# A change to a kernel

A Trainium2 kernel in raw Bass. Each change is traced through the code before it is run; then its result is given, and at the end why.

## The inputs

From the reference program:

~~~python
kernel_name = 'mk_xattn_ffn_d2_seqx_r8_b511b6'
~~~

The reference program's inputs, by name, type and shape:

~~~text
x: float32 [4, 256, 128]
ctx_1024: float32 [4, 512, 128]
mask_BxSxS2_bf1: bool [4, 256, 512]
mask_Bx1xSxS2_ik1: int32 [4, 1, 256, 512]
L0_xattn_Wq: float32 [128, 128]
L0_xattn_Wkv: float32 [128, 256]
L0_xattn_Wo: float32 [128, 128]
L0_ffn_W_r: float32 [128, 128]
L0_ffn_W_k: float32 [128, 128]
L0_ffn_W_v: float32 [128, 128]
L0_ffn_mu_r: float32 [128]
L0_ffn_mu_k: float32 [128]
L1_xattn_wQ_w: float32 [128, 128]
L1_xattn_wQ_b: float32 [128]
L1_xattn_wK_w: float32 [128, 128]
L1_xattn_wK_b: float32 [128]
L1_xattn_wV_w: float32 [128, 128]
L1_xattn_wV_b: float32 [128]
L1_xattn_wO_w: float32 [128, 128]
L1_xattn_wO_b: float32 [128]
L1_ffn_router_w: float32 [8, 128]
L1_ffn_gate_w: float32 [8, 352, 128]
L1_ffn_up_w: float32 [8, 352, 128]
L1_ffn_down_w: float32 [8, 128, 352]
~~~

## The kernel

This version passes the check below. Parts that the changes do not touch are left out, as marked.

~~~python
import concourse.bass as bass
from concourse import mybir
from contextlib import ExitStack
F32 = mybir.dt.float32
BF16 = mybir.dt.bfloat16
I32 = mybir.dt.int32
U32 = mybir.dt.uint32
ALU = mybir.AluOpType
ACT = mybir.ActivationFunctionType
AX_X = mybir.AxisListType.X
P = 128
B, SQ, SK, D = 4, 256, 512, 128
QT, KT = SQ // P, SK // P
TILES = B * QT
TOK = B * SQ
H0, D0 = 2, 64
H1, D1 = 16, 8
SPLIT = 3
ROWS = SPLIT * SPLIT * D1
GH = 4
GROUPS = H1 // GH
UNITS = B * GROUPS
MROWS = 2 * GH
R = MROWS + ROWS
E, I = 8, 352
ITILES = [(0, 128), (128, 128), (256, 96)]
HALF = P // 2
PHASE_BATCHES = (range(B // 2), range(B // 2, B))
PHASE_TOK = tuple(SQ * len(bs) for bs in PHASE_BATCHES)
PHASE_STEPS = tuple((E + (n - E) // HALF + 1) // 2 for n in PHASE_TOK)
PHASE_AT = (0, PHASE_STEPS[0])
STEPS = sum(PHASE_STEPS)
BIN_HALVES = tuple(n // HALF for n in PHASE_TOK)
BINS_ROWS = tuple(HALF * (E * n + 2 * k - n) for n, k in zip(BIN_HALVES, PHASE_STEPS))
EXPERT = 2 * I + 3 * D
STAGES = 7
STAGES_SOONER = 3
BIG = float(2 ** 32)
EPS = 1e-5
VW = D1 + 1
ROW = 2 * D + 1
NO_TOKEN = 1 << 20
YBUFS = 8
W_SIZES = [("Wq0", 128), ("Wk0", 128), ("Wv0", 128), ("Wo0", 256), ("Wr", 128), ("Wk", 128), ("Wv", 128),
           ("wQ", 128), ("wK", 128), ("wV", 128), ("wO", 128), ("router", E), ("mu_r", 1), ("mu_k", 1),
           ("bQ", 1), ("bK", 1), ("bV", 128), ("bO", 128)]
W_FIRST = 3 * 128
C_SIZES = [("ident", 128), ("tri", 128), ("rank8", QT * E), ("floor8", QT * E), ("thresholds", E * BIN_HALVES[0]), ("upto", 64), ("bins", QT * E),
           ("ids", TILES), ("row0", PHASE_STEPS[0]), ("slot_tile", 2 * PHASE_STEPS[0] * E)]
C_FIRST = 128
def columns(sizes):
    at, out = 0, {}
    for name, n in sizes:
        out[name] = (at, at + n)
        at += n
    return out, at
WCOL, WTOT = columns(W_SIZES)
CCOL, CTOT = columns(C_SIZES)
N0 = B * H0 * QT
SLOTS = N0 + 2
PLACE = {name: "A" for name in ("lnT", "q", "PV", "l2T", "rr", "vv", "l3T", "wO", "nT", "lg")}
PLACE |= {name: "M" for name in ("k0_", "wo", "kk", "fm", "oT", "pos", "Q")}
PLACE |= {name: "T" for name in ("v0_", "K", "V")}
MOVED = {}
AHEAD = 2
EARLY_AT = {"Q": 13, "parts": 13, "n0": -7, "q": -5, "k0_": -5, "PV": 5, "kk": 9, "wo": 6, "s2": 6, "n2": 7, "fm": 8, "n3": 12, "l2T": 8}
LATE_AT = {"k2": 9, "V": 4, "l3T": 12, "s0": -8, "rr": 9, "lnT": -6, "v0_": 2, "vv": 11, "s3": 11, "K": 3}
def beside0(offsets, extra):
    out = {u: list(extra.get(u, ())) for u in range(SLOTS)}
    for name, at in offsets.items():
        for b in range(AHEAD if at < 0 else 0, B):
            if 0 <= 4 * b + at < SLOTS:
                out[4 * b + at].append((name, b))
    return out
# ... lines 75 to 77 left out
FIRST_Q = {15: (0, 4), 16: (4, 8), 17: (8, 12)}
LEAD = 6
BINS_FILLED_AT = {(2, 0): 0, (8, 0): 1}
# ... lines 81 to 94 left out
ROWS_TURNED_AT, GATES_AT = (15, 0), (15, 1)
LAST_TURN = (0, 0)
BESIDE2 = {(0, 1): [("oT", 3)], (0, 3): [("wO", 3), ("s4", 3)], (1, 0): [("n4", 3)], (1, 3): [("nT", 3)], (2, 0): [("lg", 3), ("hot", 3)],
           (2, 3): [("pos", 3)], (3, 0): [("tabA", 1)], (3, 3): [("tabB", 1)]}
ROWS_IN_BESIDE = {(13, 2): 0, (13, 3): 1, (14, 1): 2, (14, 2): 3, (14, 3): 4, (15, 0): 5, (15, 2): 6, (15, 3): 7}
ROWS_IN_AT = {3: (8,), 4: (9,), 5: (10, 11), 6: (12,), 7: (13,), 8: (14,), 9: (15,)}
def experts_parts():
    return [(s, part) for s in range(-2, STEPS + 1) for part in range(4)]
def biased(u, j):
    return j == 2 or j == 3 and u < UNITS - 1
def phase_of(b):
    return b // len(PHASE_BATCHES[0])
def scores_at(u):
    return (u + 4, u + 5) if u % 2 == 0 and u + 4 < N0 else ()
# ... lines 109 to 134 left out
def placed(jobs):
    used, out = {}, {}
    for name, at in jobs:
        out[name] = (at, used.get(at, 0))
        used[at] = used.get(at, 0) + 1
    return out, used
JOBS, JOBS_AT = placed(jobs_in_order())
def norms_in_order():
    out = [("s0", 0), ("s0", 1)]
    for u in range(SLOTS):
        out += [n for n in EARLY0[u] + LATE0[u] if n[0] in ("s0", "s2", "s3")]
    for w in range(UNITS):
        for j in range(GH):
            out += [n for n in BESIDE1.get((w, j), []) if n[0] in ("s2", "s3", "s4")]
    return out + [n for at in experts_parts() for n in BESIDE2.get(at, []) if n[0] == "s4"]
NORM = {name: k + 1 for k, name in enumerate(norms_in_order())}
SCALED_BY_POOL = {("n3", 2), ("n2", 3), ("n3", 3), ("n4", 0), ("n4", 1), ("n4", 2)}
NORM_OF = {"n0": "s0", "n2": "s2", "n3": "s3", "n4": "s4"}
def build(nc, x_d, ctxT_d, m0_d, m1_d, m1k_d, w_d, moe_d, c_d, sel_d, out_d):
    scrK = nc.dram_tensor("k_parts_dram", (B, SPLIT, P, SK), BF16, kind="Internal").ap()
    scrQ = nc.dram_tensor("q_parts_dram", (B, SPLIT, P, SQ), BF16, kind="Internal").ap()
    bins_d = [nc.dram_tensor(f"binned{ph}_dram", (n, ROW), F32, kind="Internal").ap() for ph, n in enumerate(BINS_ROWS)]
    with ExitStack() as ctx:
        def sb(name, shape, dt=F32):
            return ctx.enter_context(nc.sbuf_tensor(name, shape, dt))[:]
        def sem(name):
            return ctx.enter_context(nc.semaphore(name))
        ps = ctx.enter_context(nc.psum_tensor("banks", [P, 8, 512], F32))[:]
        PLACES = {f"S{k}": ps[:, k, :] for k in range(4)} | {f"T{k}": ps[:, 4 + k, :] for k in range(2)}
        PLACES |= {"A": ps[:, 6, :], "M": ps[:, 7, :]}
        k_raw = sb("k_region", [P, 16384])
        q_raw = sb("q_region", [P, 8192])
        p_raw = sb("p_region", [P, 8192])
        c_raw = sb("ctx_region", [P, 2048])
        m0b = sb("mask0_bias", [P, TILES * SK], BF16)
        m1b = sb("mask1_bias", [P, TILES, SK], BF16)
        m1kb = sb("mask1_bias_by_key", [P, B, 6, SQ], BF16)
        v1 = sb("values1", [P, B * KT, H1, VW])
        junk = sb("scores_unused", [P, 2, SK], BF16)
        row = sb("token_rows", [P, TILES, ROW])
        lnT = sb("normed_T", [P, TOK])
        w = sb("weights", [P, WTOT])
        cst = sb("constants", [P, CTOT])
        identB = sb("ident_bf", [P, P], BF16)
# ... lines 179 to 201 left out
        def W(name):
            return w[:, WCOL[name][0]:WCOL[name][1]]
        def C(name):
            return cst[:, CCOL[name][0]:CCOL[name][1]]
        def x(t):
            return row[:, t, D:2 * D]
        def ln(t):
            return row[:, t, 0:D]
# ... lines 210 to 213 left out
        m0u = q_raw[:, 1024:2048].bitcast(m0_d.dtype)
# ... lines 215 to 219 left out
        m1ki = k_raw[:, 12288:16384].bitcast(I32).rearrange("p (b t k) -> p b t k", b=B, t=KT)
# ... lines 221 to 237 left out
        hotB = rt[:, 320:352].bitcast(BF16)
        slot_u = rt[:, 640:648].bitcast(U32)
        experts = [rt[0:1, c:c + 2 * n].bitcast(I32) for c, n in zip((848, 868), PHASE_STEPS)]
        row_at = rt[:, 976:976 + STEPS].bitcast(U32)
        x_in = [sem(f"x_in{b}") for b in range(B)]
        ident_in, w0_in, w_in, c_in = sem("ident_in"), sem("w0_in"), sem("w_in"), sem("c_in")
        ctx_in = [sem(f"ctx_in{b}") for b in range(B)]
        m0_in = [sem(f"m0_in{b}") for b in range(B)]
        m1_in, m1k_in = sem("m1_in"), sem("m1k_in")
        full = {k: sem(f"place_full_{k}") for k in PLACES}
        free = {k: sem(f"place_free_{k}") for k in PLACES}
        const_bf, tri_set, ones_set, mix_done, row0_set = sem("const_bf"), sem("tri_set"), sem("ones_set"), sem("mix_done"), sem("row0_set")
        ln0_done, ln2_done, ln3_done, ln4_done = sem("ln0_done"), sem("ln2_done"), sem("ln3_done"), sem("ln4_done")
        dve_step = sem("dve_step")
        half_set, var_ready, rstd_ready = sem("half_set"), sem("var_ready"), sem("rstd_ready")
        m0_conv, m1_conv, m1k_conv = sem("m0_conv"), sem("m1_conv"), sem("m1k_conv")
        m1k_straight = [sem(f"m1k_straight{b}") for b in range(B)]
        bias_set = sem("bias_set")
        exp0 = sem("exp0")
        k_part, k_split, k_wr = sem("k_part"), sem("k_split"), sem("k_wr")
        q_split, q_wr = sem("q_split"), sem("q_wr")
        k_in = [sem(f"k_in{b}") for b in range(B)]
        q_in = [sem(f"q_in{b}") for b in range(B)]
        kact_done = sem("kact_done")
        xb_done = sem("xb_done")
        vones = sem("values_ones")
        nm_hi, rd_done = sem("neg_max1_high"), sem("inv_sum1_done")
        sq_ready, sq_used = sem("score_q_ready"), sem("score_q_used")
        negmax1, max_rows = sem("negmax1"), sem("max_rows")
        st_ready, exp1 = sem("score_k_ready"), sem("exp1")
# ... lines 268 to 279 left out
        def bank(job):
            return PLACES[JOBS[job][0]]
        def half(job):
            return bank(job)[:, 0:SQ]
        def claim(eng, job):
            k, before = JOBS[job]
            if before:
                eng.wait_ge(free[k], before)
        def arrived(eng, job):
            k, before = JOBS[job]
            eng.wait_ge(full[k], before + 1)
        def filled(ins, job):
            ins.then_inc(full[JOBS[job][0]], 1)
        def emptied(ins, job):
            ins.then_inc(free[JOBS[job][0]], 1)
        def copied(eng, job):
            k, before = JOBS[job]
            eng.wait_ge(free[k], before + 1)
        def pipeline(step, first=-2, end=STEPS + 1):
            for s in range(first, end):
                step(s, s % 2, lambda n: 0 <= n < STEPS)
        @block.sync
        def _(sp):
            def rows_of(b):
                return x_d.rearrange("(t p) c -> p t c", p=P)[:, QT * b:QT * (b + 1), :]
            def context(b):
                sp.dma_start(c_raw[:, b * SK:(b + 1) * SK], ctxT_d[:, b * SK:(b + 1) * SK]).then_inc(ctx_in[b], 16)
            sp.dma_start(row[:, 0:QT, D:2 * D], rows_of(0)).then_inc(x_in[0], 16)
            sp.dma_start(ident, c_d[:, 0:C_FIRST]).then_inc(ident_in, 16)
            sp.dma_start(w[:, 0:W_FIRST], w_d[:, 0:W_FIRST]).then_inc(w0_in, 16)
            context(0)
            for b in range(1, B):
                sp.dma_start(row[:, QT * b:QT * (b + 1), D:2 * D], rows_of(b)).then_inc(x_in[b], 16)
            context(1)
            sp.dma_start(w[:, W_FIRST:], w_d[:, W_FIRST:]).then_inc(w_in, 16)
            sp.dma_start(cst[:, C_FIRST:], c_d[:, C_FIRST:]).then_inc(c_in, 16)
            context(2)
            context(3)
            sp.dma_start(m1ki, m1k_d).then_inc(m1k_in, 16)
            sp.dma_start(m1i, m1_d).then_inc(m1_in, 16)
            def keys_out(b):
                sp.wait_ge(k_split, b + 1)
                sp.dma_start(scrK[b].rearrange("i p n -> p i n"), k_parts[:, b % 2, :, :]).then_inc(k_wr, 16)
            def keys_back(b):
                sp.wait_ge(k_wr, 16 * (b + 1))
                sp.dma_start(k_raw[0:MROWS, b * 4096:(b + 1) * 4096].rearrange("p (u n) -> p u n", u=GROUPS),
                             sel_d[0:MROWS, :].unsqueeze(1).broadcast_to([MROWS, GROUPS, GH * SK // 2])).then_inc(k_in[b], 16)
                sp.dma_start(kst[MROWS:R, b * H1 * SK:(b + 1) * H1 * SK],
                             scrK[b].rearrange("i (d h) n -> (i d) (h n)", h=H1).unsqueeze(1)
                             .broadcast_to([SPLIT * D1, SPLIT, H1 * SK])).then_inc(k_in[b], 16)
            def queries_out(b):
                sp.dma_start(q_raw[0:MROWS, b * 2048:(b + 1) * 2048].rearrange("p (u n) -> p u n", u=2),
                             sel_d[MROWS:2 * MROWS, :].unsqueeze(1).broadcast_to([MROWS, 2, 1024])).then_inc(q_in[b], 16)
                sp.wait_ge(q_split, b + 1)
                sp.dma_start(scrQ[b].rearrange("j p n -> p j n"), q_parts).then_inc(q_wr, 16)
                sp.wait_ge(q_wr, 16 * (b + 1))
                for i in range(SPLIT):
                    at = MROWS + i * SPLIT * D1
                    sp.dma_start(qst[at:at + SPLIT * D1, b * H1 * SQ:(b + 1) * H1 * SQ],
                                 scrQ[b].rearrange("j (d h) n -> d j (h n)", h=H1)).then_inc(q_in[b], 16)
            def masks_straight(b):
                sp.wait_ge(m1k_conv, b + 1)
                for half in range(2):
                    r, o = 64 * half, 64 * (half ^ 1)
                    sp.dma_start(m1kb[o:o + 64, b, KT:, :], m1kb[r:r + 64, b, 0:2, :]).then_inc(m1k_straight[b], 16)
            keys_out(0)
            keys_back(0)
            keys_out(1)
            keys_back(1)
            keys_out(2)
            masks_straight(0)
            masks_straight(1)
            arrived(sp, f"S{N0 - 1}")
            sp.wait_ge(m0_conv, TILES - QT)
            queries_out(0)
            keys_out(3)
            sp.wait_ge(m1_conv, B)
            masks_straight(2)
            masks_straight(3)
            keys_back(2)
            arrived(sp, f"PV{B - 1}")
            queries_out(1)
            sp.wait_ge(m1k_conv, B)
            keys_back(3)
            queries_out(2)
            queries_out(3)
            sp.wait_ge(st_ready, 2 * GROUPS * GH)
            sp.dma_start(moe_w[:, 0:7 * EXPERT], moe_d[:, 0:7 * EXPERT]).then_inc(moe_w_in, 16)
            sp.wait_ge(st_ready, 3 * GROUPS * GH)
            sp.dma_start(moe_w[:, 7 * EXPERT:], moe_d[:, 7 * EXPERT:]).then_inc(moe_w_in, 16)
            second = {}
            def whose(ph, steps):
                lo = PHASE_STEPS[ph] + steps[0] - PHASE_AT[ph]
                _, r = nc.values_load_multi_w_load_instructions(experts[ph][:, lo:lo + len(steps)], engines=[sp.engine], min_val=0,
                                                                max_val=E - 1,
                                                                skip_runtime_bounds_check_because="the table is clamped to it")
                for k, s in enumerate(steps):
                    second[s] = r[k]
            def weights_in(s):
                if s >= STAGES:
                    sp.wait_ge(y_ready, s - STAGES + 1)
                sp.dma_start(stage[:, s % STAGES, :], moe_d[:, bass.ds(second[s] * EXPERT, EXPERT)]).then_inc(staged[s % STAGES], 16)
# ... lines 382 to 398 left out
        def _(pool):
            g = nc.gpsimd
            def inverse_root(what, b):
                pool.wait_ge(var_ready, NORM[what, b])
                ts = slice(QT * b, QT * (b + 1))
                g.tensor_tensor(rstd[:, ts], veps[:, ts], mhalf[:, ts], ALU.pow).then_inc(rstd_ready, 1)
                kind = {"s2": "n2", "s3": "n3", "s4": "n4"}.get(what)
                if (kind, b) in SCALED_BY_POOL:
                    pool.wait_ge(rstd_ready, NORM[what, b])
                    for t in range(QT * b, QT * (b + 1)):
                        last = g.tensor_scalar(ln(t), x(t), mv[:, t, 0:1], rstd[:, t:t + 1], ALU.subtract, ALU.mult)
                    last.then_inc({"n2": ln2_done, "n3": ln3_done, "n4": ln4_done}[kind], 1)
            def mask0(t):
                c = slice(t * SK, (t + 1) * SK)
                pool.wait_ge(m0_in[t // QT], 16)
                g.tensor_scalar(m0b[:, c], m0u[:, c], 1.0, -3.4e38, ALU.subtract, ALU.mult).then_inc(m0_conv, 1)
            def split_keys(b):
                f, p = k_rest, k_parts[:, b % 2]
                copied(pool, f"K{b}")
                if b >= 2:
                    pool.wait_ge(k_wr, 16 * (b - 1))
                g.tensor_copy(p[:, 0, :], f).then_inc(k_part, 1)
                pool.wait_ge(k_part, 3 * b + 1)
                g.tensor_tensor(f, f, p[:, 0, :], ALU.subtract).then_inc(k_part, 1)
                pool.wait_ge(k_part, 3 * b + 2)
                g.tensor_copy(p[:, 1, :], f).then_inc(k_part, 1)
                pool.wait_ge(k_part, 3 * b + 3)
                g.tensor_tensor(p[:, 2, :], f, p[:, 1, :], ALU.subtract).then_inc(k_split, 1)
            def output_bias(b):
                pool.wait_ge(w_in, 16)
                pool.wait_ge(ln3_done, b + 1)
                xs = row[:, QT * b:QT * (b + 1), D:2 * D]
                g.tensor_tensor(xs, xs, W("bO").unsqueeze(1).broadcast_to([P, QT, D]), ALU.add).then_inc(xb_done, 1)
            g.memset(mhalf, -0.5).then_inc(half_set, 1)
            g.memset(ln2T[:, 0:1], 0.0).then_inc(row0_set, 1)
            g.memset(onesB, 1.0).then_inc(ones_set, 1)
            pool.wait_ge(half_set, 1)
            inverse_root("s0", 0)
            g.memset(v1[:, :, :, D1], 1.0).then_inc(vones, 1)
            pool.wait_ge(ident_in, 16)
            g.tensor_copy(identB, ident).then_inc(const_bf, 1)
            inverse_root("s0", 1)
            mask0(2)
            mask0(3)
            inverse_root("s0", 2)
            mask0(4)
            pool.wait_ge(c_in, 16)
            g.tensor_copy(triB, C("tri")).then_inc(tri_set, 1)
            g.tensor_copy(binsB, C("bins")).then_inc(tri_set, 1)
# ... lines 448 to 466 left out
            def scatter(b):
                pool.wait_ge(ln4_done, b + 1)
                pool.wait_ge(slot_done, b + 1)
                pool.wait_ge(bins_blank[phase_of(b)], 16)
                for t in range(QT * b, QT * (b + 1)):
                    g.indirect_dma_start(bins_d[phase_of(b)], bass.IndirectOffsetOnAxis(ap=slot_u[:, t:t + 1], axis=0),
                                         row[:, t, :], None).then_inc(scattered, 16)
            def rows_in(s):
                ph = 0 if s < PHASE_AT[1] else 1
                pool.wait_ge(rows_done, 2 * (ph + 1))
                pool.wait_ge(scattered, 16 * QT * (PHASE_BATCHES[ph][-1] + 1))
                g.indirect_dma_start(gin[:, s, :], None, bins_d[ph], bass.IndirectOffsetOnAxis(ap=row_at[:, s:s + 1], axis=0))\
                    .then_inc(gin_in[s], 16)
            def max_rows_to_heads(u):
                copied(pool, f"X{u}")
                first = u * GH * SQ
                src = qst[0:MROWS, first:first + SQ].unsqueeze(1).broadcast_to([MROWS, GH - 1, SQ])
                dst = qst[0:MROWS, first + SQ:first + GH * SQ].rearrange("p (j q) -> p j q", j=GH - 1)
                g.tensor_copy(dst, src).then_inc(max_rows, 1)
            def beside(kind, b):
                if kind in ("s2", "s3", "s4"):
                    inverse_root(kind, b)
                if kind == "n3":
                    output_bias(b)
                if kind == "pos" and b in PHASE_BATCHES[0]:
                    scatter(b)
                if kind == "pos" and b == 2:
                    scatter(b)
            pool.wait_ge(ids_set, 1)
            max_rows_to_heads(0)
            for u in range(UNITS):
# ... lines 498 to 504 left out
            def step(s, par, there):
# ... lines 506 to 512 left out
                if there(s - 1):
                    pool.wait_ge(gin_in[s - 1], 16)
                    pool.wait_ge(y_copied, s)
                    g.indirect_dma_start(out_d, bass.IndirectOffsetOnAxis(ap=gin[:, s - 1, 2 * D:ROW].bitcast(U32), axis=0),
                                         yo[:, (s - 1) % YBUFS, :], None, bounds_check=TOK - 1, oob_is_err=False)\
                        .then_inc(out_done[(s - 1) % YBUFS], 16)
            pipeline(step)
        @block.scalar
        def _(act):
            a = nc.scalar
            def masks_in(b):
                act.dma_start(m0u[:, b * QT * SK:(b + 1) * QT * SK], m0_d[:, b * QT * SK:(b + 1) * QT * SK]).then_inc(m0_in[b], 16)
            def tokens(b):
                return slice(b * SQ, (b + 1) * SQ)
            def beside(kind, b):
                job = f"{kind}{b}"
                if kind == "lnT":
                    arrived(act, job)
                    emptied(a.activation(lnT[:, tokens(b)], half(job), ACT.Copy), job)
                if kind == "q":
                    arrived(act, job)
                    emptied(a.activation(q0T[:, tokens(b)], half(job), ACT.Copy, scale=-float(D0) ** -0.5), job)
                if kind == "k0_":
                    arrived(act, job)
                    emptied(a.activation(k0T[:, b * SK:(b + 1) * SK], bank(job), ACT.Copy), job)
                if kind == "v0_":
                    arrived(act, job)
                    emptied(a.activation(v0[:, b * KT:(b + 1) * KT, :], bank(job).rearrange("p (t c) -> p t c", t=KT), ACT.Copy), job)
                if kind == "K":
                    arrived(act, job)
                    if b >= 1:
                        act.wait_ge(k_split, b)
                    emptied(a.activation(k_rest, bank(job), ACT.Identity, bias=W("bK")), job)
                if kind == "l2T":
                    arrived(act, job)
                    act.wait_ge(row0_set, 1)
                    emptied(a.activation(ln2T[:, 1:SQ + 1], half(job), ACT.Copy), job)
                if kind == "PV":
                    arrived(act, job)
                    emptied(a.activation(lnT[:, tokens(b)], half(job), ACT.Copy), job)
                if kind == "kk":
                    arrived(act, job)
                    if b >= 1:
                        arrived(act, f"vv{b - 1}")
                    emptied(a.activation(kact, half(job), ACT.Relu), job)
                if kind == "rr":
                    arrived(act, job)
                    emptied(a.activation(gate, half(job).rearrange("p (t c) -> p t c", t=QT), ACT.Tanh, scale=0.5), job)
                if kind == "l3T":
                    arrived(act, job)
                    emptied(a.activation(ln3T, half(job), ACT.Copy), job)
                if kind == "oT":
                    arrived(act, job)
                    emptied(a.activation(lnT[:, tokens(b)], half(job), ACT.Copy), job)
                if kind == "nT":
                    arrived(act, job)
                    emptied(a.activation(n3T[:, tokens(b)], half(job), ACT.Copy), job)
            for b in range(B):
                masks_in(b)
            def weights0(u):
                copied(act, f"S{u}")
                a.activation(pr0[:, u % 8, :], pr0[:, u % 8, :], ACT.Exp, bias=mn0[:, u:u + 1], scale=-1.0,
                             accum_out=den0[:, u:u + 1]).then_inc(exp0, 1)
            def weights0_by_key(u):
                b, q, h = u // 4, u // 2 % 2, u % 2
                arrived(act, f"T{u}")
                if b >= 2:
                    arrived(act, f"PV{b - 2}")
                emptied(a.activation(pt0[:, b % 2, h, :, q * P:(q + 1) * P], bank(f"T{u}").rearrange("p (t q) -> p t q", t=KT),
                                     ACT.Copy), f"T{u}")
# ... lines 583 to 594 left out
            def minus_max_rows(u):
                arrived(act, f"X{u}")
                src = half(f"X{u}")[:, 0:P].bitcast(BF16)[0:MROWS, :]
                emptied(a.activation(qst[0:MROWS, u * GH * SQ:u * GH * SQ + SQ], src, ACT.Copy), f"X{u}")
            def copy_out(u):
                arrived(act, f"W{u}")
                if u >= 2:
                    arrived(act, f"O{u - 2}")
                emptied(a.activation(osb[:, u % 2, :], half(f"W{u}"), ACT.Copy), f"W{u}")
            def exps(u, j):
                n = 4 * u + j
                act.wait_ge(st_ready, n + 1)
                if j == 0 and u >= 2:
                    arrived(act, f"W{u - 2}")
                c = 2 * (j % 2)
                a.activation(pt[:, u % 2, j, :, :].rearrange("p (c t) q -> p c (t q)", c=2), ps[:, c:c + 2, :],
                             ACT.Exp, scale=float(D1) ** -0.5).then_inc(exp1, 1)
            def set_bias(u, j):
                b = u // 4
                if u % 4 == 0:
                    act.wait_ge(m1k_straight[b], 32)
                act.wait_ge(exp1, 4 * u + j - 1)
                c = 2 * (j % 2)
                a.activation(ps[:, c:c + 2, :], m1kb[:, b, 2:6, :].rearrange("p (c t) q -> p c (t q)", c=2), ACT.Copy).then_inc(bias_set, 1)
            def gates(n):
                act.wait_ge(gu_ready, n + 1)
                if n >= 2:
                    act.wait_ge(h_done, n - 1)
                a.activation(eg[:, n % 2, :], ps[:, 4 - 2 * (n % 2), 0:I], ACT.Tanh, scale=0.5).then_inc(eg_done, 1)
            def turned_rows(n):
                act.wait_ge(gT_ready, n + 1)
                if n >= 2:
                    act.wait_ge(gu_ready, n - 1)
                a.activation(ginT[:, n % 2, :], ps[:, 0 if n else 4, 0:P], ACT.Copy).then_inc(gT_copied, 1)
            def turned_h(n):
                act.wait_ge(hT_ready, n + 1)
                if n >= 2:
                    act.wait_ge(y_ready, n - 1)
                for k, (c, rows) in enumerate(ITILES):
                    last = a.activation(hT[0:rows, n % 2, k * P:(k + 1) * P], ps[0:rows, 1, k * P:(k + 1) * P], ACT.Copy, scale=0.5)
                last.then_inc(hT_copied, 1)
            def step(s, par, there):
                if there(s + 1):
                    gates(s + 1)
                for kind, b in BESIDE2.get((s, 1), []):
                    beside(kind, b)
                if there(s + 2):
                    turned_rows(s + 2)
                if there(s) and s > 0:
                    turned_h(s)
                for kind, b in BESIDE2.get((s, 2), []) + BESIDE2.get((s, 3), []):
                    beside(kind, b)
            minus_max_rows(0)
            for u in range(UNITS):
                for j in range(GH):
                    if (u, j) in BINS_FILLED_AT:
                        ph = BINS_FILLED_AT[u, j]
                        act.wait_ge(blank_set, 2)
                        act.dma_start(bins_d[ph].rearrange("(s p) c -> p s c", p=P),
                                      blank.unsqueeze(1).broadcast_to([P, BINS_ROWS[ph] // P, ROW])).then_inc(bins_blank[ph], 16)
                    exps(u, j)
                    if j == 1 and u >= 1:
# ... lines 657 to 672 left out
        def _(dve):
            v = nc.vector
            steps = [0]
            def chain(ins):
                steps[0] += 1
                ins.then_inc(dve_step, 1)
                dve.wait_ge(dve_step, steps[0])
            def layer_stats(ts):
                for t in ts:
                    last = v.bn_stats(stats[:, t, :], x(t))
                chain(last)
                for t in ts:
                    last = v.bn_aggr(mv[:, t, :], stats[:, t, :])
                chain(last)
                return v.tensor_scalar(veps[:, ts[0]:ts[-1] + 1], mv[:, ts[0]:ts[-1] + 1, 1], EPS, None, ALU.add)
            def layer_scale(what, b, done):
                dve.wait_ge(rstd_ready, NORM[NORM_OF[what], b])
                for t in range(QT * b, QT * (b + 1)):
                    last = v.tensor_scalar(ln(t), x(t), mv[:, t, 0:1], rstd[:, t:t + 1], ALU.subtract, ALU.mult)
                last.then_inc(done, 1)
            def beside(kind, b):
# ... lines 694 to 700 left out
                if kind == "mix":
                    dve.wait_ge(w_in, 16)
                    chain(v.tensor_scalar(omu[:, :], w[:, WCOL["mu_r"][0]:WCOL["mu_r"][0] + 2], -1.0, 1.0, ALU.mult, ALU.add))
                    for n, (name, mu) in enumerate((("Wk", W("mu_k")), ("Wk", omu[:, 1:2]), ("Wr", W("mu_r")), ("Wr", omu[:, 0:1]))):
                        v.tensor_scalar(mixed[:, n, :], W(name), mu, None, ALU.mult).then_inc(mix_done, 1)
                if kind == "V":
                    arrived(dve, job)
# ... lines 708 to 726 left out
                if kind == "k2":
                    copied(dve, f"kk{b}")
                    v.tensor_tensor(kact, kact, kact, ALU.mult).then_inc(kact_done, 1)
                if kind == "vv":
                    copied(dve, f"rr{b}")
# ... lines 732 to 742 left out
                if kind == "c1":
                    dve.wait_ge(m1_in, 16)
                    v.tensor_scalar(m1b[:, ts[0]:ts[-1] + 1, :], m1i[:, ts[0]:ts[-1] + 1, :], 0.0, -BIG, ALU.is_equal, ALU.mult)\
                        .then_inc(m1_conv, 1)
                if kind == "c1k":
                    dve.wait_ge(m1k_in, 16)
                    v.tensor_scalar(m1kb[:, b, 0:KT, :], m1ki[:, b, :, :], 0.0, -BIG, ALU.is_equal, ALU.mult).then_inc(m1k_conv, 1)
                if kind == "fm":
                    arrived(dve, job)
                    emptied(v.tensor_scalar(fq[:, b % 2, :], half(job), -float(SK) * BIG, None, ALU.is_gt), job)
                    copied(dve, job)
                if kind == "Q":
                    arrived(dve, job)
# ... lines 756 to 786 left out
            def per_tile(c, b):
                return rt[:, c + QT * b:c + QT * (b + 1)]
            def alongside(ins):
                steps[0] += 1
                ins.then_inc(dve_step, 1)
# ... lines 792 to 831 left out
            def table_ends(ph):
                n = BIN_HALVES[ph]
                upto = rt[:, 912:976].rearrange("p (e j) -> p e j", e=E)
                chain(v.reduce_sum(ntile, flags.rearrange("p (e j) -> p e j", e=E), AX_X))
                alongside(v.tensor_scalar(spare, ntile, -1.0, float(n), ALU.mult, ALU.add))
                chain(v.tensor_tensor(upto, ntile.unsqueeze(1).broadcast_to([P, E, E]), C("upto").rearrange("p (e j) -> p e j", e=E), ALU.mult))
                chain(v.reduce_sum(tend, upto, AX_X))
# ... lines 839 to 854 left out
            def masked_min(u):
                b, q = u // 4, u // 2 % 2
                t = QT * b + q
                arrived(dve, f"S{u}")
                if t >= QT:
                    dve.wait_ge(m0_conv, t - QT + 1)
                if u >= 8:
                    arrived(dve, f"T{u - 8}")
                ins = v.tensor_tensor_reduce(out=pr0[:, u % 8, :], in0=bank(f"S{u}"), in1=m0b[:, t * SK:(t + 1) * SK], scale=1.0,
                                             scalar=float("3e38"), op0=ALU.add, op1=ALU.min, accum_out=mn0[:, u:u + 1])
                emptied(ins, f"S{u}")
            def maximum(u, j, q, scores):
                return v.tensor_tensor_reduce(out=junk[:, q, :], in0=scores, in1=m1b[:, QT * (u // 4) + q, :],
                                              scale=1.0, scalar=-3e38, op0=ALU.add, op1=ALU.max,
                                              accum_out=mx1[:, u % 2, q, j:j + 1])
            def first_maximum(n):
                u, j, q = n // 8, n % 8 // 2, n % 2
                arrived(dve, f"QS{n}")
                dve.wait_ge(m1_conv, 1)
                if n >= 2:
                    copied(dve, f"QS{n - 2}")
                emptied(maximum(u, j, q, bank(f"QS{n}")), f"QS{n}")
                if n % 8 == 7:
                    for k in range(n - 3, n + 1):
                        copied(dve, f"QS{k}")
                    minus_maximum(u)
            def minus_maximum(u):
                par = u % 2
                if u >= 2:
                    arrived(dve, f"X{u - 2}")
                v.tensor_scalar(nm1[:, par, :, 0, :], mx1[:, par, :, :], -1.0, None, ALU.mult).then_inc(nm_hi, 1)
                dve.wait_ge(nm_hi, u + 1)
                v.scalar_tensor_tensor(nm1[:, par, :, 1, :], mx1[:, par, :, :], -1.0, nm1[:, par, :, 0, :],
                                       ALU.mult, ALU.subtract).then_inc(negmax1, 1)
# ... lines 889 to 906 left out
            def maxima(h):
                u, j = h // GH, h % GH
                if u % 4 == 0:
                    dve.wait_ge(m1_conv, u // 4 + 1)
                for q in range(QT):
                    dve.wait_ge(sq_ready, 2 * (h - LEAD) + q + 1)
                    maximum(u, j, q, ps[:, 4 + q, :]).then_inc(sq_used, 1)
            def normalise(u):
                par, b, grp = u % 2, u // 4, u % 4
                arrived(dve, f"O{u}")
                src = half(f"O{u}").rearrange("p (q j c) -> p q j c", q=QT, j=GH)
                v.reciprocal(rden[:, par, :, :], src[:, :, :, D1]).then_inc(rd_done, 1)
                dve.wait_ge(rd_done, u + 1)
                dst = otok[:, QT * b:QT * (b + 1), grp * 32:(grp + 1) * 32].rearrange("p q (j d) -> p q j d", j=GH)
                emptied(v.tensor_tensor(dst, src[:, :, :, 0:D1], rden[:, par, :, :].unsqueeze(3).broadcast_to([P, QT, GH, D1]),
                                        ALU.mult), f"O{u}")
# ... lines 923 to 937 left out
            def step(s, par, there):
# ... lines 939 to 943 left out
                if there(s + 1):
# ... lines 945 to 949 left out
                    dve.wait_ge(silu_done, s + 2)
                    v.tensor_tensor(hh[:, nxt, :], ps[:, 5 - 2 * nxt, 0:I], eg[:, nxt, :], ALU.mult).then_inc(h_done, 1)
                for kind, b in BESIDE2.get((s, 2), []):
                    beside(kind, b)
                if there(s - 1):
                    dve.wait_ge(y_ready, s)
                    if s - 1 >= YBUFS:
                        dve.wait_ge(out_done[(s - 1) % YBUFS], 16 * ((s - 1) // YBUFS))
                    v.tensor_tensor(yo[:, (s - 1) % YBUFS, :], ps[:, 6, 0:P], gin[:, s - 1, D:2 * D], ALU.add).then_inc(y_copied, 1)
                for kind, b in BESIDE2.get((s, 3), []):
                    beside(kind, b)
            pipeline(step)
        @block.tensor
        def _(pe):
            m = nc.tensor
            def transposes(job, src, n):
                for t in range(n):
                    last = m.transpose(bank(job)[:, t * P:(t + 1) * P], src(t), ident)
                filled(last, job)
            def by_token(job, src, weight):
                for t in range(QT):
                    last = m.matmul(bank(job)[:, t * P:(t + 1) * P], src(t), W(weight), start=True, stop=True)
                filled(last, job)
            def at(b, t):
                return slice(b * SQ + t * P, b * SQ + (t + 1) * P)
            def context(b):
                pe.wait_ge(ctx_in[b], 16)
                return c_raw[:, b * SK:(b + 1) * SK]
            def values(job, b, weight):
                cx = context(b)
                for t in range(KT):
                    last = m.matmul(bank(job)[:, t * P:(t + 1) * P], cx[:, t * P:(t + 1) * P], W(weight), start=True, stop=True)
                filled(last, job)
            def beside(kind, b):
# ... lines 984 to 1038 left out
                if kind == "fm":
                    pe.wait_ge(m1k_conv, b + 1)
                    pe.wait_ge(ones_set, 1)
                    for t in range(KT):
# ... lines 1043 to 1080 left out
            def scores0(u):
                b, q, h = u // 4, u // 2 % 2, u % 2
                job = f"S{u}"
                claim(pe, job)
                copied(pe, f"q{b}")
                copied(pe, f"k0_{b}")
                r = slice(D0 * h, D0 * (h + 1))
                filled(m.matmul(bank(job), q0T[r, at(b, q)], k0T[r, b * SK:(b + 1) * SK], start=True, stop=True), job)
            def score_q(u, j, q, out):
                return m.matmul(out, qst[0:R, (u * GH + j) * SQ + q * P:(u * GH + j) * SQ + (q + 1) * P],
                                kst[0:R, (u * GH + j) * SK:(u * GH + j + 1) * SK], start=True, stop=True)
            def batch_in(b):
                pe.wait_ge(k_in[b], 32)
                pe.wait_ge(q_in[b], 64)
            pe.wait_ge(ident_in, 16)
            pe.wait_ge(const_bf, 1)
            beside("lnT", 0)
            pe.wait_ge(w0_in, 16)
            beside("k0_", 0)
# ... lines 1100 to 1120 left out
            def scores_q(h):
                u, j = h // GH, h % GH
                if u % 4 == 0 and j == 0:
                    batch_in(u // 4)
                for q in range(QT):
                    n = 2 * (h - LEAD) + q
                    if n >= 2:
                        pe.wait_ge(sq_used, n - 1)
                    else:
                        copied(pe, ("K", "V")[q] + str(B - 1))
                    score_q(u, j, q, ps[:, 4 + q, :]).then_inc(sq_ready, 1)
            def scores_k(u, j):
                b, n = u // 4, 4 * u + j
# ... lines 1134 to 1137 left out
                if u % 4 == 0 and j == 0:
                    pe.wait_ge(m1k_conv, b + 1)
                if n >= 2:
                    pe.wait_ge(exp1, n - 1)
                else:
                    for c in range(2):
                        copied(pe, f"QS{2 * LEAD - 4 + 2 * n + c}")
                first = 2 * (j % 2)
                if biased(u, j):
                    pe.wait_ge(bias_set, 2 * u + j - 1)
                else:
                    for c in range(2):
                        for half in range(2):
                            r = slice(64 * half, 64 * (half + 1))
                            o = slice(64 * (half ^ c), 64 * ((half ^ c) + 1))
                            m.matmul(ps[o, first + c, :], identB[r, r], m1kb[r, b, 2 - 2 * c:4 - 2 * c, :].rearrange("p t q -> p (t q)"),
                                     start=True, stop=False, skip_group_check=True)
                for c in range(2):
                    for t in range(2):
                        k = (u * GH + j) * SK + (2 * c + t) * P
                        last = m.matmul(ps[:, first + c, t * SQ:(t + 1) * SQ], kst[0:R, k:k + P],
                                        qst[0:R, (u * GH + j) * SQ:(u * GH + j + 1) * SQ], start=False, stop=True, skip_group_check=True)
                last.then_inc(st_ready, 1)
# ... lines 1161 to 1173 left out
            def turn_max(u):
                claim(pe, f"X{u}")
                pe.wait_ge(negmax1, u + 1)
                out = half(f"X{u}")[:, 0:P].bitcast(BF16)
                for q in range(QT):
                    last = m.transpose(out[0:MROWS, q * P:(q + 1) * P], nm1[:, u % 2, q, :, :].rearrange("p a j -> p (a j)"), identB)
                filled(last, f"X{u}")
            def turn_out(u):
                claim(pe, f"O{u}")
                copied(pe, f"W{u}")
                transposes(f"O{u}", lambda q: osb[:, u % 2, q * P:(q + 1) * P], QT)
            expert = []
            def load_expert(s):
                ph = s // PHASE_AT[1] if s < STEPS else 1
                ph = min(ph, 1)
                pe.wait_ge(experts_done, ph + 1)
                n = s - PHASE_AT[ph]
                _, r = nc.values_load_multi_w_load_instructions(experts[ph][:, n:n + 1], engines=[pe.engine], min_val=0, max_val=E - 1,
                                                                skip_runtime_bounds_check_because="the table is clamped to it")
                expert.append(r[0])
            def half_weights(s, r, c, n):
                if r == 0:
                    return moe_w[:, bass.ds(expert[s] * EXPERT + c, n)]
                return stage[:, s % STAGES, c:c + n]
# ... lines 1198 to 1211 left out
            def turn_rows(n):
                if n >= 1:
                    pe.wait_ge(gT_copied, n)
                pe.wait_ge(gin_in[n], 16)
                m.transpose(ps[:, 0 if n else 4, 0:P], gin[:, n, 0:D], ident).then_inc(gT_ready, 1)
            def turn_h(n):
                pe.wait_ge(h_done, n + 1)
                if n >= 1:
                    pe.wait_ge(hT_copied, n)
                for k, (c, rows) in enumerate(ITILES):
                    last = m.transpose(ps[0:rows, 1, k * P:(k + 1) * P], hh[:, n % 2, c:c + rows], ident)
                last.then_inc(hT_ready, 1)
            def down(n):
                pe.wait_ge(hT_copied, n + 1)
                if n >= 1:
                    pe.wait_ge(y_copied, n)
                for k, (_, rows) in enumerate(ITILES):
                    first, second = (half_weights(n, r, 2 * I + k * D, D) for r in range(2))
                    c = k * P + HALF
                    m.matmul(ps[0:HALF, 6, 0:P], hT[0:rows, n % 2, c - HALF:c], first[0:rows], start=k == 0, stop=k == 2)
                    last = m.matmul(ps[HALF:P, 6, 0:P], hT[0:rows, n % 2, c:c + HALF], second[0:rows], start=k == 0, stop=k == 2)
                last.then_inc(y_ready, 1)
            def step(s, par, there):
                def amid():
                    if (s, 0) == LAST_TURN:
                        turn_out(UNITS - 1)
                    for kind, b in BESIDE2.get((s, 0), []):
                        beside(kind, b)
# ... lines 1240 to 1280 left out
def kernel(**inputs):
# ... lines 1282 to 1285 left out
    def by_dim(t):
        return t.reshape(t.shape[0], H1, D1).transpose(0, 2, 1).reshape(t.shape[0], D)
    def col(t):
        return t.reshape(D, 1)
# ... lines 1290 to 1305 left out
    def put(name, value):
        const[:, CCOL[name][0]:CCOL[name][1]] = np.asarray(value, np.float32).reshape(-1, CCOL[name][1] - CCOL[name][0])
# ... lines 1308 to 1310 left out
    put("rank8", np.tile(E - e, QT))
    put("floor8", np.tile(0.5 * (e == E - 1), QT))
    put("thresholds", np.tile(HALF * np.arange(BIN_HALVES[0]), E))
    put("upto", e[None, :] <= e[:, None])
    put("bins", np.tile(PHASE_TOK[0] // P * e, QT))
# ... lines 1316 to 1322 left out
    def rows(t):
        return np.ascontiguousarray(t.reshape(TILES, P, SK).transpose(1, 0, 2)).reshape(P, TILES * SK)
    experts = np.zeros((D, E, EXPERT), np.float32)
    experts[:, :, 0:I] = a["L1_ffn_gate_w"].transpose(2, 0, 1)
    experts[:, :, I:2 * I] = a["L1_ffn_up_w"].transpose(2, 0, 1)
    for n, (at, size) in enumerate(ITILES):
        experts[0:size, :, 2 * I + n * D:2 * I + (n + 1) * D] = a["L1_ffn_down_w"][:, :, at:at + size].transpose(2, 0, 1)
    m1 = a["mask_Bx1xSxS2_ik1"].reshape(B, SQ, SK)
    by_key = m1.transpose(0, 2, 1).reshape(B, KT, 2, P // 2, SQ)
    by_key = np.concatenate([by_key[:, KT // 2:, ::-1], by_key[:, :KT // 2]], axis=1)
    arrays = {
        "x_dram": a["x"].reshape(TOK, D),
        "ctxT_dram": a["ctx_1024"].reshape(B * SK, D).T,
        "mask0_dram": rows(a["mask_BxSxS2_bf1"].view(np.uint8)),
        "mask1_dram": rows(m1).reshape(P, TILES, SK),
        "mask1k_dram": by_key.reshape(B * KT, P, SQ).transpose(1, 0, 2),
# ... lines 1339 to 1345 left out
    args = [nc.dram_tensor(k, t.shape, mybir.dt.from_np(t.dtype), kind="ExternalInput").ap() for k, t in arrays.items()]
    out = nc.dram_tensor("out_dram", (TOK, D), F32, kind="ExternalOutput").ap()
# ... lines 1348 to 1351 left out
~~~

## The check

Each version is built for the chip and then run in the instruction-level simulator with its race detector on. The run must end, and the outputs must be finite and agree with the reference within bounds. A version can fail by a data race, a semaphore race, a deadlock, NaN or inf, wrong values, a read of memory that it has not written, or a refusal by the build. The simulator fills memory that was never written with NaN and refuses most reads of bytes that still belong to an earlier tile. The race detector takes semaphore waits and drains, with what follows from them, as order. Queue order serves between TensorE's matmuls and transposes, except in the row-tile case below; on another engine it does not order a compute instruction's write after an earlier compute instruction's read, whatever the distance. It also counts as data races, when nothing orders them, two engines on one PSUM bank and 32-partition quadrant, reads included; two matmuls from different row tiles of one tiling mode into one bank and quadrant; and two Pool instructions in which different Q7 cores both read or both write the same 16 partitions, the cores being counted from each operand's start partition. A wait on an engine's compute instruction covers its earlier compute instructions. Most reads of SBUF or PSUM bytes last written under another tensor's name are refused, padding included.

## Change 1, to the kernel above

~~~diff
--- before.py
+++ after.py
@@ -168,7 +168,7 @@
         c_raw = sb("ctx_region", [P, 2048])
         m0b = sb("mask0_bias", [P, TILES * SK], BF16)
         m1b = sb("mask1_bias", [P, TILES, SK], BF16)
-        m1kb = sb("mask1_bias_by_key", [P, B, 6, SQ], BF16)
+        m1kb = sb("mask1_bias_by_key", [P, B, KT, SQ], BF16)
         v1 = sb("values1", [P, B * KT, H1, VW])
         junk = sb("scores_unused", [P, 2, SK], BF16)
         row = sb("token_rows", [P, TILES, ROW])
@@ -241,8 +241,8 @@
         row_at = rt[:, 976:976 + STEPS].bitcast(U32)
         x_in = [sem(f"x_in{b}") for b in range(B)]
         ident_in, w0_in, w_in, c_in = sem("ident_in"), sem("w0_in"), sem("w_in"), sem("c_in")
-        ctx_in = [sem(f"ctx_in{b}") for b in range(B)]
-        m0_in = [sem(f"m0_in{b}") for b in range(B)]
+        ctx_in = [sem(f"ctx_in{b}") for b in range(B - 1)]
+        m0_in = [sem(f"m0_in{b}") for b in range(2)]
         m1_in, m1k_in = sem("m1_in"), sem("m1k_in")
         full = {k: sem(f"place_full_{k}") for k in PLACES}
         free = {k: sem(f"place_free_{k}") for k in PLACES}
@@ -251,13 +251,13 @@
         dve_step = sem("dve_step")
         half_set, var_ready, rstd_ready = sem("half_set"), sem("var_ready"), sem("rstd_ready")
         m0_conv, m1_conv, m1k_conv = sem("m0_conv"), sem("m1_conv"), sem("m1k_conv")
-        m1k_straight = [sem(f"m1k_straight{b}") for b in range(B)]
         bias_set = sem("bias_set")
         exp0 = sem("exp0")
         k_part, k_split, k_wr = sem("k_part"), sem("k_split"), sem("k_wr")
         q_split, q_wr = sem("q_split"), sem("q_wr")
         k_in = [sem(f"k_in{b}") for b in range(B)]
         q_in = [sem(f"q_in{b}") for b in range(B)]
+        k_ones_in = [sem(f"k_ones_in{b}") for b in range(0, B, 2)]
         kact_done = sem("kact_done")
         xb_done = sem("xb_done")
         vones = sem("values_ones")
@@ -302,8 +302,8 @@
         def _(sp):
             def rows_of(b):
                 return x_d.rearrange("(t p) c -> p t c", p=P)[:, QT * b:QT * (b + 1), :]
-            def context(b):
-                sp.dma_start(c_raw[:, b * SK:(b + 1) * SK], ctxT_d[:, b * SK:(b + 1) * SK]).then_inc(ctx_in[b], 16)
+            def context(b, n=1):
+                sp.dma_start(c_raw[:, b * SK:(b + n) * SK], ctxT_d[:, b * SK:(b + n) * SK]).then_inc(ctx_in[b], 16)
             sp.dma_start(row[:, 0:QT, D:2 * D], rows_of(0)).then_inc(x_in[0], 16)
             sp.dma_start(ident, c_d[:, 0:C_FIRST]).then_inc(ident_in, 16)
             sp.dma_start(w[:, 0:W_FIRST], w_d[:, 0:W_FIRST]).then_inc(w0_in, 16)
@@ -313,8 +313,7 @@
             context(1)
             sp.dma_start(w[:, W_FIRST:], w_d[:, W_FIRST:]).then_inc(w_in, 16)
             sp.dma_start(cst[:, C_FIRST:], c_d[:, C_FIRST:]).then_inc(c_in, 16)
-            context(2)
-            context(3)
+            context(2, 2)
             sp.dma_start(m1ki, m1k_d).then_inc(m1k_in, 16)
             sp.dma_start(m1i, m1_d).then_inc(m1_in, 16)
             def keys_out(b):
@@ -322,8 +321,11 @@
                 sp.dma_start(scrK[b].rearrange("i p n -> p i n"), k_parts[:, b % 2, :, :]).then_inc(k_wr, 16)
             def keys_back(b):
                 sp.wait_ge(k_wr, 16 * (b + 1))
-                sp.dma_start(k_raw[0:MROWS, b * 4096:(b + 1) * 4096].rearrange("p (u n) -> p u n", u=GROUPS),
-                             sel_d[0:MROWS, :].unsqueeze(1).broadcast_to([MROWS, GROUPS, GH * SK // 2])).then_inc(k_in[b], 16)
+                if b % 2 == 0:
+                    if b:
+                        sp.wait_ge(m1k_conv, B)
+                    sp.dma_start(k_raw[0:MROWS, b * 4096:(b + 2) * 4096].rearrange("p (u n) -> p u n", u=2 * GROUPS),
+                                 sel_d[0:MROWS, :].unsqueeze(1).broadcast_to([MROWS, 2 * GROUPS, GH * SK // 2])).then_inc(k_ones_in[b // 2], 16)
                 sp.dma_start(kst[MROWS:R, b * H1 * SK:(b + 1) * H1 * SK],
                              scrK[b].rearrange("i (d h) n -> (i d) (h n)", h=H1).unsqueeze(1)
                              .broadcast_to([SPLIT * D1, SPLIT, H1 * SK])).then_inc(k_in[b], 16)
@@ -337,29 +339,19 @@
                     at = MROWS + i * SPLIT * D1
                     sp.dma_start(qst[at:at + SPLIT * D1, b * H1 * SQ:(b + 1) * H1 * SQ],
                                  scrQ[b].rearrange("j (d h) n -> d j (h n)", h=H1)).then_inc(q_in[b], 16)
-            def masks_straight(b):
-                sp.wait_ge(m1k_conv, b + 1)
-                for half in range(2):
-                    r, o = 64 * half, 64 * (half ^ 1)
-                    sp.dma_start(m1kb[o:o + 64, b, KT:, :], m1kb[r:r + 64, b, 0:2, :]).then_inc(m1k_straight[b], 16)
             keys_out(0)
             keys_back(0)
             keys_out(1)
             keys_back(1)
             keys_out(2)
-            masks_straight(0)
-            masks_straight(1)
             arrived(sp, f"S{N0 - 1}")
             sp.wait_ge(m0_conv, TILES - QT)
             queries_out(0)
             keys_out(3)
             sp.wait_ge(m1_conv, B)
-            masks_straight(2)
-            masks_straight(3)
             keys_back(2)
             arrived(sp, f"PV{B - 1}")
             queries_out(1)
-            sp.wait_ge(m1k_conv, B)
             keys_back(3)
             queries_out(2)
             queries_out(3)
@@ -410,7 +402,7 @@
                     last.then_inc({"n2": ln2_done, "n3": ln3_done, "n4": ln4_done}[kind], 1)
             def mask0(t):
                 c = slice(t * SK, (t + 1) * SK)
-                pool.wait_ge(m0_in[t // QT], 16)
+                pool.wait_ge(m0_in[1], 16)
                 g.tensor_scalar(m0b[:, c], m0u[:, c], 1.0, -3.4e38, ALU.subtract, ALU.mult).then_inc(m0_conv, 1)
             def split_keys(b):
                 f, p = k_rest, k_parts[:, b % 2]
@@ -521,7 +513,8 @@
         def _(act):
             a = nc.scalar
             def masks_in(b):
-                act.dma_start(m0u[:, b * QT * SK:(b + 1) * QT * SK], m0_d[:, b * QT * SK:(b + 1) * QT * SK]).then_inc(m0_in[b], 16)
+                n = 1 if b == 0 else B - 1
+                act.dma_start(m0u[:, b * QT * SK:(b + n) * QT * SK], m0_d[:, b * QT * SK:(b + n) * QT * SK]).then_inc(m0_in[b], 16)
             def tokens(b):
                 return slice(b * SQ, (b + 1) * SQ)
             def beside(kind, b):
@@ -567,7 +560,7 @@
                 if kind == "nT":
                     arrived(act, job)
                     emptied(a.activation(n3T[:, tokens(b)], half(job), ACT.Copy), job)
-            for b in range(B):
+            for b in range(2):
                 masks_in(b)
             def weights0(u):
                 copied(act, f"S{u}")
@@ -612,10 +605,10 @@
             def set_bias(u, j):
                 b = u // 4
                 if u % 4 == 0:
-                    act.wait_ge(m1k_straight[b], 32)
+                    act.wait_ge(m1k_conv, b + 1)
                 act.wait_ge(exp1, 4 * u + j - 1)
                 c = 2 * (j % 2)
-                a.activation(ps[:, c:c + 2, :], m1kb[:, b, 2:6, :].rearrange("p (c t) q -> p c (t q)", c=2), ACT.Copy).then_inc(bias_set, 1)
+                a.activation(ps[:, c:c + 2, :], m1kb[:, b, :, :].rearrange("p (c t) q -> p c (t q)", c=2), ACT.Copy).then_inc(bias_set, 1)
             def gates(n):
                 act.wait_ge(gu_ready, n + 1)
                 if n >= 2:
@@ -746,7 +739,7 @@
                         .then_inc(m1_conv, 1)
                 if kind == "c1k":
                     dve.wait_ge(m1k_in, 16)
-                    v.tensor_scalar(m1kb[:, b, 0:KT, :], m1ki[:, b, :, :], 0.0, -BIG, ALU.is_equal, ALU.mult).then_inc(m1k_conv, 1)
+                    v.tensor_scalar(m1kb[:, b, :, :], m1ki[:, b, :, :], 0.0, -BIG, ALU.is_equal, ALU.mult).then_inc(m1k_conv, 1)
                 if kind == "fm":
                     arrived(dve, job)
                     emptied(v.tensor_scalar(fq[:, b % 2, :], half(job), -float(SK) * BIG, None, ALU.is_gt), job)
@@ -973,7 +966,7 @@
             def at(b, t):
                 return slice(b * SQ + t * P, b * SQ + (t + 1) * P)
             def context(b):
-                pe.wait_ge(ctx_in[b], 16)
+                pe.wait_ge(ctx_in[min(b, B - 2)], 16)
                 return c_raw[:, b * SK:(b + 1) * SK]
             def values(job, b, weight):
                 cx = context(b)
@@ -1090,7 +1083,8 @@
                 return m.matmul(out, qst[0:R, (u * GH + j) * SQ + q * P:(u * GH + j) * SQ + (q + 1) * P],
                                 kst[0:R, (u * GH + j) * SK:(u * GH + j + 1) * SK], start=True, stop=True)
             def batch_in(b):
-                pe.wait_ge(k_in[b], 32)
+                pe.wait_ge(k_ones_in[b // 2], 16)
+                pe.wait_ge(k_in[b], 16)
                 pe.wait_ge(q_in[b], 64)
             pe.wait_ge(ident_in, 16)
             pe.wait_ge(const_bf, 1)
@@ -1147,11 +1141,8 @@
                     pe.wait_ge(bias_set, 2 * u + j - 1)
                 else:
                     for c in range(2):
-                        for half in range(2):
-                            r = slice(64 * half, 64 * (half + 1))
-                            o = slice(64 * (half ^ c), 64 * ((half ^ c) + 1))
-                            m.matmul(ps[o, first + c, :], identB[r, r], m1kb[r, b, 2 - 2 * c:4 - 2 * c, :].rearrange("p t q -> p (t q)"),
-                                     start=True, stop=False, skip_group_check=True)
+                        m.matmul(ps[:, first + c, :], identB, m1kb[:, b, 2 * c:2 * c + 2, :].rearrange("p t q -> p (t q)"), start=True, stop=False,
+                                 skip_group_check=True)
                 for c in range(2):
                     for t in range(2):
                         k = (u * GH + j) * SK + (2 * c + t) * P
@@ -1328,8 +1319,7 @@
     for n, (at, size) in enumerate(ITILES):
         experts[0:size, :, 2 * I + n * D:2 * I + (n + 1) * D] = a["L1_ffn_down_w"][:, :, at:at + size].transpose(2, 0, 1)
     m1 = a["mask_Bx1xSxS2_ik1"].reshape(B, SQ, SK)
-    by_key = m1.transpose(0, 2, 1).reshape(B, KT, 2, P // 2, SQ)
-    by_key = np.concatenate([by_key[:, KT // 2:, ::-1], by_key[:, :KT // 2]], axis=1)
+    by_key = m1.transpose(0, 2, 1)
     arrays = {
         "x_dram": a["x"].reshape(TOK, D),
         "ctxT_dram": a["ctx_1024"].reshape(B * SK, D).T,
~~~

### Trace

1. The hunks in order.
   - `m1kb` shrinks from 6 to KT=4 tiles per batch.
   - `ctx_in` has 3 semaphores, `m0_in` has 2, `m1k_straight` goes, and `k_ones_in` gains 2.
   - `context(b, n)`: batches 2 and 3 share one DMA on `ctx_in[2]`.
   - `keys_back`: the rows 0:8 constants of `k_raw` are loaded once per batch pair; the `m1k_conv` wait moves to b=2.
   - `masks_straight` and its calls go, as does the SP wait on `m1k_conv` before `keys_back(3)`.
   - `mask0` waits `m0_in[1]`; `masks_in` issues two DMAs.
   - `set_bias` waits `m1k_conv` and reads all of `m1kb[:, b]`; `c1k` writes all of it.
   - PE `context` clamps its index; `batch_in` waits `k_ones_in` and `k_in` at 16.
   - `scores_k` bias: one 128-row matmul per bank instead of two 64-row ones.
   - Host `by_key` becomes a plain transpose.

2. Are the mask tiles still paired with the right keys? Before, `concatenate([by_key[:, KT // 2:, ::-1], by_key[:, :KT // 2]])` put keys 256..511 with halves swapped in tiles 0,1, keys 0..255 in tiles 2,3, and the SP DMAs made tiles 4,5 the unswapped copy. Now `m1.transpose(0, 2, 1)` is [4,512,256], and `by_key.reshape(B * KT, P, SQ)` gives tile t = keys 128t..128t+127, with keys on partitions after the transpose. The score matmul for bank `first + c`, columns `t * SQ`, uses keys `(2 * c + t) * P`. The new bias matmul reads `m1kb[:, b, 2 * c:2 * c + 2, :]`: for c=0 tiles 0,1, for c=1 tiles 2,3. These match. `set_bias` splits four tiles as `p (c t) q -> p c (t q)`, giving the same assignment, shape [128,2,512] on both sides.

3. Does `fm` depend on the old permutation? Its operands are partly left out. The printed loop is `for t in range(KT)` with `ones_set`, and DVE compares with `-float(SK) * BIG`, a sum over all 512 keys. Such a sum is the same in any key order, and tiles 0..3 held every key once before and still do.

4. Is the new bias matmul legal? `identB` is [128,128] bf16; the moving operand is 2*256=512 bf16 columns; the output is one bank, 512 fp32. 1.0 times 0 or -2^32 is exact. `const_bf` is awaited at the head of the PE program, after Pool writes `identB`. The `exp1, n - 1` wait still precedes reuse of the two banks. The split into two row tiles disappears, so no pair of row tiles remains there.

5. Do the accumulate bits still suit the ACT-written bias? The Trainium skill's PSUM page says ScalarE writes do not change the bits, and a matmul without the first flag adds only where they are set. For u=0, j=0 the matmuls with `start=True` cover all 512 columns and 128 partitions of banks 0 and 1; j=1 does so for banks 2 and 3. At j=2, `biased` is true: ACT overwrites banks 0,1, and the `start=False` matmuls add. For u=15, `biased(15,3)` is false, so the bias again goes through PE. Coverage is whole in every case.

6. Can ACT read `m1kb` before its write? `set_bias` at u=0 waits `m1k_conv >= 1`; at u=4, 2; at u=12, 4. `c1k` increments once per batch on DVE after writing all four tiles. The removed DMAs were the only other writers of this buffer, so no second wait is needed. Tiles 4,5 have no printed reader left. `m1k_straight` also has no printed wait left.

7. Who writes rows 0:8 of the keys? At b=0 one DMA covers `k_raw[0:8, 0:8192]`, viewed as 8 groups of 1024 words, against `sel_d` broadcast to [8,8,1024]. At b=2 it covers 8192:16384. In bf16 terms batch b starts at 8192b, or word 4096b, so the pair fits. PE `batch_in(1)` waits `k_ones_in[0] >= 16`; `batch_in(3)` waits `k_ones_in[1]`. Each semaphore has a single 16 increment, and `k_in[b]` now gets exactly one DMA, awaited at 16. Rows 8:80 go by the other DMA, on disjoint partitions.

8. Does the paired write come too early? For b=2 it reaches batch 3's words 12288:16384, where `m1ki` lives. The new `sp.wait_ge(m1k_conv, B)` holds it until all four conversions have read `m1ki`. `keys_back(3)` follows on SP, after that same wait, so its removed wait is covered. `m1_conv >= B` still precedes `keys_back(2)`. For b=0 the write reaches words 4096:8192 after `k_wr >= 16` rather than 32. The printed view of early `k_raw` is `m1ki`, outside that range; remaining views are partly left out. No printed line places a reader or writer in 4096:8192 then. Later use of the region by PE waits the DMA's own semaphore.

9. Could SP's order deadlock? After `keys_out(3)` and `m1_conv >= 4`, it waits `k_wr >= 48` and `m1k_conv >= 4`. The old code waited `m1k_conv >= 4` inside `masks_straight(3)` at the same place, before `keys_back(2)`. No wait has moved ahead of what it once followed. Dropping `masks_straight(0)` and `(1)` only lets `queries_out(0)` start earlier; it still needs `S15` full and `m0_conv >= 6`. Those order the `q_raw` overwrite: S15's claim needs masked_min(11), which is behind the first mask work on DVE, and Pool's six conversions cover tiles 2..7.

10. Do the merged loads cover their readers? `masks_in(1)` has n=3: bytes 1024..4096 of `m0u`, which is 1024 words, 4096 bytes. Pool's printed `mask0(2)` to `mask0(4)`, and the `m0_conv` count of 6 for tiles 2..7, all lie in that load. Tiles 0,1 belong to `m0_in[0]`; that converter is left out. `context(2, 2)` loads columns 1024:2048, all of the rest of `c_raw`; PE maps b=3 to `ctx_in[2]`, one increment of 16. The indices 0..2 stay in range.

11. Space and count: `m1kb` drops by 4*2*256*2 = 4096 bytes per partition. Semaphores change by -1 -2 -4 +2, a fall of five. Neither limit is approached by the change.

12. Weighing. Layout, bits, counts and waits all agree. The riskiest access is the paired constant DMA: its half over `m1ki` is closed by `sp.wait_ge(m1k_conv, B)`, and its readers by `pe.wait_ge(k_ones_in[b // 2], 16)`. The residual doubt is an unseen view over words 4096:8192. The forecast is a pass.

Verdict before the run: it passes the check (chance of passing: 90 in 100).

### Result

The version passed the check. It also gave the right result on a Trainium2 chip.

## Why change 1 passed

A near version failed with a semaphore race:

~~~text
SemaphoreRace: SP (I-89) increments semaphore 162:k_ones_in from 16 to 32 and is not ordered after PE (I-2673)'s wait for it >= 16, which can be met by SP (I-68) (incremented it to 16) and also by this update: on hardware the wait may pass after either.
~~~

From that version to this one:

~~~diff
--- before.py
+++ after.py
@@ -258,5 +258,5 @@
         k_in = [sem(f"k_in{b}") for b in range(B)]
         q_in = [sem(f"q_in{b}") for b in range(B)]
-        k_ones_in = sem("k_ones_in")
+        k_ones_in = [sem(f"k_ones_in{b}") for b in range(0, B, 2)]
         kact_done = sem("kact_done")
         xb_done = sem("xb_done")
@@ -323,6 +323,8 @@
                 sp.wait_ge(k_wr, 16 * (b + 1))
                 if b % 2 == 0:
+                    if b:
+                        sp.wait_ge(m1k_conv, B)
                     sp.dma_start(k_raw[0:MROWS, b * 4096:(b + 2) * 4096].rearrange("p (u n) -> p u n", u=2 * GROUPS),
-                                 sel_d[0:MROWS, :].unsqueeze(1).broadcast_to([MROWS, 2 * GROUPS, GH * SK // 2])).then_inc(k_ones_in, 16)
+                                 sel_d[0:MROWS, :].unsqueeze(1).broadcast_to([MROWS, 2 * GROUPS, GH * SK // 2])).then_inc(k_ones_in[b // 2], 16)
                 sp.dma_start(kst[MROWS:R, b * H1 * SK:(b + 1) * H1 * SK],
                              scrK[b].rearrange("i (d h) n -> (i d) (h n)", h=H1).unsqueeze(1)
@@ -351,5 +353,4 @@
             arrived(sp, f"PV{B - 1}")
             queries_out(1)
-            sp.wait_ge(m1k_conv, B)
             keys_back(3)
             queries_out(2)
@@ -1083,5 +1084,5 @@
                                 kst[0:R, (u * GH + j) * SK:(u * GH + j + 1) * SK], start=True, stop=True)
             def batch_in(b):
-                pe.wait_ge(k_ones_in, 16 * (b // 2 + 1))
+                pe.wait_ge(k_ones_in[b // 2], 16)
                 pe.wait_ge(k_in[b], 16)
                 pe.wait_ge(q_in[b], 64)
~~~

The change merges constant loads for keys, so batches 0 and 1 share one DMA and batches 2 and 3 another. The easiest place to break was their completion count.

In the near version both DMAs ended on one semaphore: `.then_inc(k_ones_in, 16)`, and PE waited `16 * (b // 2 + 1)`. The message names it: SP I-89 takes `k_ones_in` from 16 to 32, unordered after PE I-2673's wait for 16, which either update can meet. The deciding rule is that an increment that a `wait_ge` did not count, but that can help to meet it, must be ordered after that wait or after the increments it counted; here it is ordered after neither. The Trainium skill's DMA page gives the mechanism: engines finish independently, so two DMAs in flight on one semaphore can fill its count before the first has landed; it asks for one semaphore per in-flight slot.

The passing version has `k_ones_in[b // 2]`, one increment of 16 each, and `pe.wait_ge(k_ones_in[b // 2], 16)`, so only one DMA can satisfy each wait.

Separately, the b=2 load overwrites words 12288:16384, where `m1ki` lies; `if b: sp.wait_ge(m1k_conv, B)` holds it until all four conversions. The near version had that wait only before `keys_back(3)`; its message does not report that overlap, and whether it races there is not shown.

The trace in hindsight. One sentence of step 9, "No wait has moved ahead of what it once followed", is false, though harmless: the `k_wr` wait for 48 in `keys_back(2)` once followed the `m1k_conv` wait for 4 in `masks_straight(3)` and now comes just before it, with no SP instruction between the two. Step 7 decided it: each of the two `k_ones_in` semaphores gets a single increment of 16, and `k_in[b]` now gets one DMA. Recounted: 8 groups of 1024 words fill 0:8192; `m1kb` falls by 4096 bytes; semaphores fall by five. Step 8 found the second guard, `m1k_conv`.

Steps 3, 8, 9 and 10 lean on left-out lines: the `fm` operands, other views of `k_raw`, the placing of `S15` and the order on DVE, and the converter of tiles 0 and 1. The pass closes the doubt over words 4096:8192 for the simulator, and the chip run gave the right result.

To carry over. When DMAs are merged or regrouped, check that no two that may be in flight share a completion semaphore whose lower wait either can meet, and that a widened destination still waits for readers of the bytes it newly covers.
